# A change to a kernel

A Trainium2 kernel in Tile for eight cores. Each change is traced through the code before it is run; then its result is given, and at the end why.

## The inputs

From the reference program:

~~~python
kernel_name = 'mk_adj_resnorm_d4_adj_r2_918bee'
~~~

The reference program's inputs, by name, type and shape, before any split over the cores:

~~~text
x: bfloat16 [32, 256, 128]
adj: bfloat16 [32, 256, 256]
L0_gnn_W_t: bfloat16 [128, 128]
L0_gnn_b_t: bfloat16 [128]
L0_gnn_W_h: bfloat16 [128, 128]
L0_gnn_theta: bfloat16 [128, 128]
L1_gnn_eps: bfloat16 [1]
L1_gnn_W1: bfloat16 [128, 256]
L1_gnn_b1: bfloat16 [256]
L1_gnn_W2: bfloat16 [256, 128]
L1_gnn_b2: bfloat16 [128]
L2_gnn_w_se: bfloat16 [3, 128]
L2_gnn_b_se: bfloat16 [3]
L2_gnn_conv1_w: bfloat16 [128, 128, 1]
L2_gnn_bn1_g: bfloat16 [128]
L2_gnn_bn1_b: bfloat16 [128]
L2_gnn_bn1_m: bfloat16 [128]
L2_gnn_bn1_v: bfloat16 [128]
L2_gnn_conv2_w: bfloat16 [128, 128, 17]
L2_gnn_bn2_g: bfloat16 [128]
L2_gnn_bn2_b: bfloat16 [128]
L2_gnn_bn2_m: bfloat16 [128]
L2_gnn_bn2_v: bfloat16 [128]
L2_gnn_w_msg: bfloat16 [128, 128]
L2_gnn_b_msg: bfloat16 [128]
L2_gnn_w_ih: bfloat16 [384, 256]
L2_gnn_b_ih: bfloat16 [384]
L2_gnn_w_hh: bfloat16 [384, 128]
L2_gnn_b_hh: bfloat16 [384]
L3_gnn_W_q: bfloat16 [128, 128]
L3_gnn_W_k: bfloat16 [128, 128]
L3_gnn_W_v: bfloat16 [128, 128]
L3_gnn_W_e: bfloat16 [8, 1]
L3_gnn_W_o: bfloat16 [128, 128]
~~~

## The kernel

This version passes the check below. Parts that the changes do not touch are left out, as marked.

~~~python
import ml_dtypes
import numpy as np
from concourse import bass, mybir
from concourse.libnrt import ArmIdentity
from concourse.replica_groups import get_dma_mask_from_physical
BF = mybir.dt.bfloat16
F32 = mybir.dt.float32
ACT = mybir.ActivationFunctionType
ALU = mybir.AluOpType
AX = mybir.AxisListType
NBAT = 4
NB = 1
NG = NBAT // NB
W = NB * 256
NBLK = NB * 2
NEG = -1.0e30
LIMIT = 1.0e24
BOUND = 86.0
def input_shard_spec():
    c = ("core_a", "core_b", "hbm")
    return {"x": (c, None, None), "adj": (c, None, None)}
def _consts():
    bf = ml_dtypes.bfloat16
    eye = np.eye(128, dtype=np.float32)
    C = eye - 1.0 / 128
    J = np.full((128, 128), 1.0 / 128, np.float32)
# ... lines 27 to 34 left out
    big = np.concatenate([eye, C, J, I3, I2.reshape(128, 128), pm, blk], axis=1)
    return big.astype(bf)
def kernel(tc, ins, outs):
    nc = tc.nc
    out = outs[0]
    from contextlib import ExitStack
    es = ExitStack()
    with es:
        const = es.enter_context(tc.tile_pool(name="const", bufs=1))
        wk = es.enter_context(tc.tile_pool(name="wk", bufs=4))
        ps = es.enter_context(tc.tile_pool(name="ps", bufs=4, space=bass.MemoryType.PSUM))
        pS = es.enter_context(tc.tile_pool(name="pS", bufs=4, space=bass.MemoryType.PSUM))
        def ct(shape, dt, name):
            return const.tile(shape, dt, name=name, tag=name)
        turn = {"n": 0, "mix": True}
        def psum(name="p", dt=F32, big=None):
            n = 512 if dt == F32 else 1024
            if big is None:
                turn["n"] += 1
                big = turn["mix"] and turn["n"] % 8 < 4
            if big:
                return pS.tile([128, n], dt, name=name, tag="S")
            return ps.tile([128, n], dt, name=name, tag="p")
        mm = nc.tensor.matmul
        keep = tc.keep_in_program_order
        cst = ct([128, 770], BF, "cst")
        cdram = nc.inline_tensor(_consts(), name="cst_table")
# ... lines 62 to 68 left out
        btc = ct([128, 1], BF, "btc")
        ld = nc.sync.dma_start
        ldA = nc.scalar.dma_start
        ld(out=adj_sb[:, 0:1], in_=ar[:, 0:1])
# ... lines 73 to 79 left out
        ld(out=adj_sb[:, 2:4], in_=ar[:, 2:4])
        nc.gpsimd.dma_start(out=btc[:], in_=ins["L0_gnn_b_t"][:].rearrange("(d o) -> d o", o=1))
        every = [ct([128, 8, 256], BF, "every%d" % g) for g in range(NG)]
        chk = ct([128, NBAT], BF, "chk")
        chk1 = ct([1, NBAT], BF, "chk1")
        chk8 = ct([1, 8, NBAT], BF, "chk8")
        okt = ct([1, 1], mybir.dt.int32, "okt")
        mhalf = ct([128, NBAT * 2], F32, "mhalf")
        nc.vector.memset(mhalf[:], -0.5)
        warm = ct([128, 1], F32, "warm")
        nc.scalar.activation(out=warm[:], in_=mhalf[:, 0:1], func=ACT.Exp)
        VR = {}
        rows = ct([32, 128], BF, "rows")
# ... lines 93 to 131 left out
        ld(out=wmsg[:], in_=ins["L2_gnn_w_msg"][:, :])
        nc.gpsimd.dma_start(out=wih[:], in_=ins["L2_gnn_w_ih"][:, :].rearrange("(k p) d -> p k d", p=128))
        nc.gpsimd.dma_start(out=whh[:], in_=ins["L2_gnn_w_hh"][:, :].rearrange("(k p) d -> p k d", p=128))
        ld(out=bmsg[0:1, :], in_=ins["L2_gnn_b_msg"][:].rearrange("(o d) -> o d", o=1))
        ld(out=wq[:], in_=ins["L3_gnn_W_q"][:, :])
# ... lines 137 to 154 left out
        U = ct([128, NBAT * 2, 96], BF, "U")
        nc.vector.memset(U[:], 0.0)
        nc.vector.memset(U[:, :, 11:13], 1.0)
        nc.vector.memset(U[:, :, 41:43], 1.0)
        nc.vector.memset(BDv[:], 0.0)
        nc.vector.memset(BDv[0:64, :, :, :, 16:17], 1.0)
        nc.vector.memset(BDv[64:128, :, :, :, 33:34], 1.0)
        pm = ct([128, 2], F32, "pm")
        nc.vector.tensor_copy(out=pm[:], in_=pmb)
        adjT = ct([128, NBAT, 2, 256], BF, "adjT")
        mskT = ct([128, NBAT, 2, 256], BF, "mskT")
        AM = ct([128, NBAT, 2, 2, 256], BF, "AM")
        xT = ct([128, NBAT * 256], BF, "xT")
        def rsq(dst, src, eps, t=None):
            n = dst.shape[1]
            if t is None:
                t = wk.tile([128, n], F32, name="rq", tag="rq")[:]
            nc.vector.tensor_scalar(out=t, in0=src, scalar1=eps, scalar2=None, op0=ALU.add)
            nc.gpsimd.tensor_tensor(out=dst, in0=t, in1=mhalf[:, 0:n], op=ALU.pow)
        normb = ct([128, NBAT * 2], BF, "normb")
        degs = ct([128, NBAT * 2], F32, "degs")
        xs = ct([128, NBAT * 2, 128], BF, "xs")
        def prep(g):
            b0 = g * NB
            for b in range(b0, b0 + NB):
# ... lines 180 to 187 left out
                (nc.vector.tensor_copy if b < 2 else nc.scalar.copy)(
                    out=adjT[:, b].rearrange("p q n -> p (q n)"), in_=tp[:, 0:512])
            tp = psum("xt", BF)
            for k in range(NBLK):
                nc.tensor.transpose(tp[:, k * 128:(k + 1) * 128], x_sb[:, b0 + k // 2, k % 2, :], ident)
            nc.scalar.copy(out=xT[:, b0 * 256:b0 * 256 + W], in_=tp[:, 0:W])
            yield
            dp = psum("deg")
            for k in range(NBLK):
                for q in range(2):
                    mm(dp[:, k:k + 1], adjT[:, b0 + k // 2, q, (k % 2) * 128:(k % 2 + 1) * 128], ones[:, 0:1],
                       start=q == 0, stop=q == 1)
            rsq(normb[:, b0 * 2:b0 * 2 + NBLK], dp[:, 0:NBLK], 1e-6, degs[:, b0 * 2:b0 * 2 + NBLK])
            yield
        def prep_mask():
            keep(nc.vector.tensor_scalar(
                out=mskT[:], in0=adjT[:], scalar1=0.0, scalar2=NEG, op0=ALU.is_equal, op1=ALU.mult))
            for h in range(2):
                nc.sync.dma_start(out=AM[0:64, :, :, h, :], in_=adjT[h * 64:(h + 1) * 64])
                nc.sync.dma_start(out=AM[64:128, :, :, h, :], in_=mskT[h * 64:(h + 1) * 64])
        cols = ct([128, 32], F32, "cols")
        hb = ct([128, 8], F32, "hb")
        w_hn = ct([128, 128], BF, "w_hn")
        w2c = ct([128, 2, 128], BF, "w2c")
        I1 = ct([128, 128], BF, "I1")
        b2c = ct([128, 1], F32, "b2c")
        def prep_w0():
            nc.vector.tensor_scalar(out=hb[:, 0:1], in0=btc[:], scalar1=0.5, scalar2=None, op0=ALU.mult)
            nc.vector.tensor_scalar(out=w_hn[:], in0=w_h[:], scalar1=-1.0, scalar2=None, op0=ALU.mult)
        def col(nme, k=0):
            c = VR[nme] + k
            return cols[:, c:c + 1]
        def prep_w1():
            tp = psum("vt", BF)
            nc.tensor.transpose(tp[:, 0:32], rows[:], ident[0:32, 0:32])
            nc.vector.tensor_copy(out=cols[:], in_=tp[:, 0:32])
            sm = wk.tile([128, 2], F32, name="sm", tag="sm")
            keep(nc.vector.tensor_reduce(out=sm[:], in_=w2[:], axis=AX.X, op=ALU.add))
            nc.vector.tensor_scalar(out=sm[:], in0=sm[:], scalar1=1.0 / 128, scalar2=None, op0=ALU.mult)
            for k in range(2):
                nc.vector.tensor_scalar(out=w2c[:, k, :], in0=w2[:, k, :], scalar1=sm[:, k:k + 1], scalar2=None, op0=ALU.subtract)
            e1 = wk.tile([128, 1], F32, name="e1", tag="e1")
            keep(nc.vector.tensor_scalar(out=e1[:], in0=eps_b[:], scalar1=1.0, scalar2=None, op0=ALU.add))
            nc.vector.tensor_scalar(out=I1[:], in0=ident, scalar1=e1[:], scalar2=None, op0=ALU.mult)
            b2b = wk.tile([128, 1], BF, name="b2b", tag="b2b")
            nc.vector.tensor_copy(out=b2b[:], in_=col("L1_gnn_b2"))
            p = psum("b2")
            mm(p[:, 0:1], Cc, b2b[:], start=True, stop=True)
            nc.vector.tensor_copy(out=b2c[:], in_=p[:, 0:1])
# ... lines 237 to 245 left out
        def prep_w2a():
            g_, b_, m_, v_ = (cols[:, VR["L2_gnn_bn1_" + z]:VR["L2_gnn_bn1_" + z] + 2] for z in "gbmv")
            rs = wk.tile([128, 2], F32, name="rs", tag="rs")
            rsq(rs[:], v_, 1e-5)
            nc.vector.tensor_tensor(out=bnv[:, 0:2], in0=rs[:], in1=g_, op=ALU.mult)
            t = wk.tile([128, 2], F32, name="rt", tag="rt")
            nc.vector.tensor_tensor(out=t[:], in0=m_, in1=bnv[:, 0:2], op=ALU.mult)
            nc.vector.tensor_tensor(out=bnv[:, 2:4], in0=b_, in1=t[:], op=ALU.subtract)
            nc.vector.tensor_scalar(out=c1s[:], in0=c1w[:], scalar1=bnv[:, 0:1], scalar2=None, op0=ALU.mult)
            nc.vector.tensor_copy(out=seT[:], in_=cols[:, VR["w_se"]:VR["w_se"] + 3])
            bi, bh = VR["L2_gnn_b_ih"], VR["L2_gnn_b_hh"]
            t = wk.tile([128, 2], F32, name="gt", tag="gt")
            nc.vector.tensor_tensor(out=t[:], in0=cols[:, bi:bi + 2], in1=cols[:, bh:bh + 2], op=ALU.add)
            nc.vector.tensor_scalar(out=gb[:, 0:2], in0=t[:], scalar1=0.5, scalar2=None, op0=ALU.mult)
            nc.vector.tensor_scalar(out=gb[:, 3:4], in0=cols[:, bh + 2:bh + 3], scalar1=0.5, scalar2=None, op0=ALU.mult)
            nc.vector.tensor_copy(out=gb[:, 2:3], in_=cols[:, bi + 2:bi + 3])
        def tr_into(srcs, dst_flat, scale=None, eng=None):
            n = len(srcs)
            for s in range(0, n, 8):
                m = min(8, n - s)
                tp = psum("wt", BF)
                for k in range(m):
                    nc.tensor.transpose(tp[:, k * 128:(k + 1) * 128], srcs[s + k], ident)
                dst = dst_flat[:, s * 128:(s + m) * 128]
                if scale is not None:
                    nc.scalar.activation(out=dst, in_=tp[:, 0:m * 128], func=ACT.Copy, scale=scale)
                else:
                    (eng or nc.vector.tensor_copy)(out=dst, in_=tp[:, 0:m * 128])
        def prep_w2b():
            tr_into([c1w_s[:] for c1w_s in (c1s,)], c1T[:])
            tr_into([wmsg[:]], wmT[:])
            c2f = c2T[:].rearrange("i t o -> i (t o)")
            for lo in range(0, 17, 4):
                hi = min(17, lo + 4)
                tr_into([c2w[:, :, t] for t in range(lo, hi)], c2f[:, lo * 128:hi * 128])
                yield
            nc.vector.tensor_tensor(out=c2s[:], in0=c2T[:, 0:16:2, :], in1=c2T[:, 1:17:2, :], op=ALU.add)
            for c in range(2):
                tr_into([wih[:, g, c * 128:(c + 1) * 128] for g in range(3)],
                        wiT[:, c].rearrange("i g o -> i (g o)"))
                yield
            tr_into([whh[:, g, :] for g in range(2)], whT[:, 0:2].rearrange("i g o -> i (g o)"))
            tr_into([whh[:, 2, :]], whT[:, 2], scale=0.5)
            yield
        wqT = ct([128, 128], BF, "wqT")
# ... lines 291 to 293 left out
        WB = ct([128, 4, 128], BF, "WB")
# ... lines 295 to 298 left out
        def prep_w3():
            tr_into([wq[:]], wqT0[:], scale=0.25)
            tr_into([wkk[:]], wkT[:])
            tr_into([wv[:]], wvT[:])
            p = psum("wo")
            mm(p[:, 0:128], wo[:], Cc, start=True, stop=True)
            nc.vector.tensor_copy(out=woT[:], in_=p[:, 0:128])
            yield
            Gs = []
            for w_, nm in ((wqT0, "gq"), (wkT, "gk")):
                p = psum(nm)
                mm(p[:, 0:128], w_[:], w_[:], start=True, stop=True)
                G = wk.tile([128, 128], BF, name=nm, tag=nm)
                nc.vector.tensor_tensor(out=G[:], in0=p[:, 0:128], in1=blk, op=ALU.mult)
                Gs.append(G)
            yield
            p = psum("gt")
            mm(p[:, 0:128], Gs[0][:], Gs[1][:], start=True, stop=True)
            mm(p[:, 128:256], Gs[1][:], Gs[0][:], start=True, stop=True)
            T = wk.tile([128, 256], BF, name="gT", tag="gT")
            nc.scalar.copy(out=T[:], in_=p[:, 0:256])
            yield
            p = psum("gt2")
            mm(p[:, 0:128], T[:, 128:256], T[:, 0:128], start=True, stop=True)
            jT = wk.tile([128, 128], BF, name="jk", tag="jk")
            ssT = wk.tile([128, 1], BF, name="ssT", tag="ssT")
            with nc.allow_low_precision("a bound with margin"):
                nc.scalar.activation(out=jT[:], in_=p[:, 0:128], func=ACT.Square, accum_out=ssT[:])
            yield
            md = wk.tile([128, 2], F32, name="md", tag="md")
            nc.vector.tensor_reduce(out=md[:, 0:1], in_=we[:], axis=AX.X, op=ALU.max, apply_absolute_value=True)
            nc.vector.tensor_reduce(out=md[:, 1:2], in_=degs[:], axis=AX.X, op=ALU.max)
            nc.vector.tensor_tensor(out=md[:, 0:1], in0=md[:, 0:1], in1=md[:, 1:2], op=ALU.mult)
            p = psum("gh")
            mm(p[:, 0:1], blk, ssT[:], start=True, stop=True)
            hs8 = wk.tile([128, 1], F32, name="hs8", tag="hs8")
            nc.vector.tensor_copy(out=hs8[:], in_=p[:, 0:1])
            nc.gpsimd.tensor_tensor(out=hs8[:], in0=hs8[:], in1=eighth[:], op=ALU.pow)
            yield
            nc.vector.scalar_tensor_tensor(out=hs8[:], in0=hs8[:], scalar=128.0, in1=md[:, 0:1],
                                           op0=ALU.mult, op1=ALU.add)
            okp = wk.tile([128, 1], BF, name="okp", tag="okp")
            nc.vector.tensor_scalar(out=okp[:], in0=hs8[:], scalar1=BOUND, scalar2=None, op0=ALU.is_le)
            yield
            p = psum("ga")
            mm(p[:, 0:1], ones[:], okp[:], start=True, stop=True)
            fl = wk.tile([128, 1], F32, name="fl", tag="fl")
            nc.vector.tensor_scalar(out=fl[:], in0=p[:, 0:1], scalar1=127.5, scalar2=None, op0=ALU.is_ge)
            nc.vector.tensor_scalar(out=pen[:], in0=fl[:], scalar1=-1.0e30, scalar2=1.0e30, op0=ALU.mult, op1=ALU.add)
            nc.vector.tensor_scalar(out=wqT[:], in0=wqT0[:], scalar1=fl[:], scalar2=None, op0=ALU.mult)
            wes = wk.tile([128, 8], BF, name="wes", tag="wes")
            nc.vector.tensor_scalar(out=wes[:], in0=we[:], scalar1=fl[:], scalar2=None, op0=ALU.mult)
            yield
            nc.gpsimd.tensor_tensor(
                out=WB[0:64].rearrange("k g (a j) -> k g a j", a=2),
                in0=I2[0:64].rearrange("k (a j) -> k a j", a=2).unsqueeze(1).broadcast_to([64, 4, 2, 64]),
                in1=wes[0:64].rearrange("k (g a) -> k g a", a=2).unsqueeze(3).broadcast_to([64, 4, 2, 64]),
                op=ALU.mult)
            nc.gpsimd.tensor_copy(out=WB[64:128], in_=I2[64:128].unsqueeze(1).broadcast_to([64, 4, 128]))
        def bslice(g):
            return range(g * NB, (g + 1) * NB)
        def lnN(c_ps, dst, nm):
            ss = wt([128, NBLK], F32, "ss" + nm)
            junk = wt([128, 128], BF, "jk")
            for k in range(NBLK):
                nc.scalar.activation(out=junk[:], in_=c_ps[:, k * 128:(k + 1) * 128], func=ACT.Square,
                                     scale=float(128 ** -0.5), accum_out=ss[:, k:k + 1])
            yield
            rs = wt([128, NBLK], F32, "rsn")
            rsq(rs[:], ss[:], 1e-5)
            yield
            nc.vector.tensor_tensor(
                out=dst, in0=c_ps[:, 0:W].rearrange("p (k d) -> p k d", d=128),
                in1=rs[:].unsqueeze(2).broadcast_to([128, NBLK, 128]), op=ALU.mult)
        st = {}
        def wt(shape, dt, nm):
            return wk.tile(shape, dt, name=nm, tag=nm)
        def rowscale(rs):
            rb = psum("rb")
            for k in range(NBLK):
                mm(rb[:, k * 128:(k + 1) * 128], rs[:, k:k + 1].broadcast_to([128, 128]), ident, start=True, stop=True)
            return rb
        def L0(g):
            b0 = g * NB
            gs = slice(b0 * 256, b0 * 256 + W)
            nc.vector.tensor_tensor(
                out=xs[:, b0 * 2:b0 * 2 + NBLK, :], in0=x_sb[:, b0:b0 + NB].rearrange("p b q d -> p (b q) d"),
# ... lines 386 to 390 left out
            ap_ = psum("agg")
            for i, b in enumerate(bslice(g)):
                for q in range(2):
                    mm(ap_[:, i * 256:(i + 1) * 256], xs[:, b * 2 + q, :], adjT[:, b, q, :], start=q == 0, stop=q == 1)
            yield
            hs = wt([128, W], BF, "hs")
# ... lines 397 to 400 left out
            t = wt([128, W], BF, "t0")
            nc.scalar.activation(out=t[:], in_=lg[:, 0:W], func=ACT.Tanh, scale=0.5, bias=hb[:, 0:1])
            yield
            gt = wt([128, W], BF, "g0")
# ... lines 405 to 408 left out
            Q = psum("Q")
            mm(Q[:, 0:W], w_hn[:], xT[:, gs], start=True, stop=False)
            mm(Q[:, 0:W], theta[:], hs[:], start=False, stop=True)
            yield
            u = wt([128, W], BF, "u0")
# ... lines 414 to 418 left out
            rl = wt([128, W], BF, "rl")
            nc.scalar.activation(out=rl[:], in_=o[:], func=ACT.Relu, scale=-1.0)
            ex = wt([128, W], BF, "ex")
            nc.scalar.activation(out=ex[:], in_=rl[:], func=ACT.Exp, scale=-1.0)
            xo = wt([128, W], BF, "xo")
            nc.gpsimd.tensor_tensor(out=xo[:], in0=xT[:, gs], in1=o[:], op=ALU.add)
            yield
            c = psum("c0")
            for k in range(NBLK):
                s = slice(k * 128, (k + 1) * 128)
                for j, tt in enumerate((xo, rl, ex)):
                    mm(c[:, s], tt[:, s], Cc, start=j == 0, stop=j == 2)
            x1 = wt([128, NBLK, 128], BF, "x1")
            yield
            yield from lnN(c, x1[:], "0")
            st["x1", g] = x1
            yield
        def lnT(c, x_out, bias, eps, nm):
            sq = wt([128, W], BF, "sq")
            nc.scalar.activation(out=sq[:], in_=c[:, 0:W], func=ACT.Square, bias=bias if bias is not None else 0.0)
            csb = wt([128, W], BF, "csb")
            if bias is None:
                nc.scalar.copy(out=csb[:], in_=c[:, 0:W])
            else:
                nc.scalar.activation(out=csb[:], in_=c[:, 0:W], func=ACT.Identity, bias=bias)
            yield
            vp = psum("var")
# ... lines 446 to 454 left out
        def L1(g):
            x1 = st["x1", g]
            hp = psum("h1")
            first = True
            for i, b in enumerate(bslice(g)):
                cs = slice(i * 256, (i + 1) * 256)
                mm(hp[:, cs], x1[:, i * 2, :], adjT[:, b, 0, :], start=first, stop=False, skip_group_check=True)
                first = False
                mm(hp[:, cs], x1[:, i * 2 + 1, :], adjT[:, b, 1, :], start=False, stop=False, skip_group_check=True)
                for q in range(2):
                    k = i * 2 + q
                    mm(hp[:, k * 128:(k + 1) * 128], x1[:, k, :], I1[:], start=False, stop=True, skip_group_check=True)
            yield
            hT = wt([128, W], BF, "hT")
# ... lines 469 to 471 left out
            for k in range(2):
                up = psum("u1")
                mm(up[:, 0:W], w1[:, k * 128:(k + 1) * 128], hT[:], start=True, stop=True)
                if k == 0:
                    nc.scalar.activation(out=uT[:, k, :], in_=up[:, 0:W], func=ACT.Relu, bias=col("L1_gnn_b1", k))
                else:
                    nc.vector.tensor_scalar(out=uT[:, k, :], in0=up[:, 0:W], scalar1=col("L1_gnn_b1", k), scalar2=0.0,
                                            op0=ALU.add, op1=ALU.max)
            yield
            c = psum("c1")
            mm(c[:, 0:W], w2c[:, 0, :], uT[:, 0, :], start=True, stop=False, skip_group_check=True)
            mm(c[:, 0:W], w2c[:, 1, :], uT[:, 1, :], start=False, stop=False, skip_group_check=True)
            for k in range(NBLK):
                mm(c[:, k * 128:(k + 1) * 128], x1[:, k, :], ident, start=False, stop=True, skip_group_check=True)
            x2 = wt([128, W], BF, "x2T")
            yield from lnT(c, x2[:], b2c[:], 1e-5, "1")
            st["x2", g] = x2
            yield
        def L2(g):
# ... lines 491 to 494 left out
            nc.scalar.activation(
                out=h1p[:, b0:b0 + NB, :, 4:132],
                in_=p[:, 0:W].rearrange("c (b q p) -> c b q p", b=NB, q=2),
                func=ACT.Relu, bias=bnv[:, 2:3])
            k0 = b0 * 2
            sp = psum("s")
# ... lines 501 to 505 left out
            def two(c0, step, w):
                return Ug[:, :, c0:c0 + 2 * step].rearrange("p k (r c) -> p k r c", r=2)[:, :, :, 0:w]
            qh = wt([128, NBLK], F32, "qh")
            nc.scalar.copy(out=two(32, 6, 3), in_=spv.unsqueeze(2).broadcast_to([128, NBLK, 2, 3]))
# ... lines 510 to 540 left out
            LT = wt([16, W], BF, "LT")
            RT = wt([16, W], BF, "RT")
# ... lines 543 to 545 left out
            A = wt([128, NB, 2, 256], BF, "A")
# ... lines 547 to 556 left out
            for k in range(NBLK):
                s = slice(k * 128, (k + 1) * 128)
                mm(mp[:, s], x2[:, s], wmT[:], start=True, stop=False)
                mm(mp[:, s], ones[:], bmsg[:], start=False, stop=True)
            yield
            msg = wt([128, NBLK, 128], BF, "msg")
# ... lines 563 to 581 left out
            def gate(gi, with_h, with_i):
                p = psum("g%d" % gi)
                terms = []
                if with_h:
                    terms.append((whT[:, gi, :], x2))
                if with_i:
                    terms += [(wiT[:, 0, gi, :], xc), (wiT[:, 1, gi, :], xn)]
                for j, (w_, x_) in enumerate(terms):
                    mm(p[:, 0:W], w_, x_[:], start=j == 0, stop=j == len(terms) - 1)
                return p
            yield
            pr = gate(0, True, True)
            yield
            tr = wt([128, W], BF, "tr")
            nc.scalar.activation(out=tr[:], in_=pr[:, 0:W], func=ACT.Tanh, scale=0.5, bias=gb[:, 0:1])
            yield
            ph = gate(2, True, False)
            yield
            phb = wt([128, W], BF, "u0")
            nc.scalar.activation(out=phb[:], in_=ph[:, 0:W], func=ACT.Identity, bias=gb[:, 3:4])
            yield
            pn = gate(2, False, True)
            v = wt([128, W], F32, "vv")
            nc.vector.scalar_tensor_tensor(out=v[:], in0=tr[:], scalar=1.0, in1=phb[:], op0=ALU.add, op1=ALU.mult)
# ... lines 606 to 609 left out
            nn = wt([128, W], BF, "nn")
            nc.scalar.activation(out=nn[:], in_=w_[:], func=ACT.Tanh, bias=gb[:, 2:3])
            yield
            df = wt([128, W], BF, "df")
            nc.vector.tensor_tensor(out=df[:], in0=x2[:], in1=nn[:], op=ALU.subtract)
            pz = gate(1, True, True)
            tz = wt([128, W], BF, "tz")
            nc.scalar.activation(out=tz[:], in_=pz[:, 0:W], func=ACT.Tanh, scale=0.5, bias=gb[:, 1:2])
            yield
            f2 = wt([128, W], BF, "f2")
            nc.vector.tensor_tensor(out=f2[:], in0=tz[:], in1=df[:], op=ALU.mult)
            yield
            c = psum("c2")
            mm(c[:, 0:W], I3, x2[:], start=True, stop=False)
            mm(c[:, 0:W], Cc, nn[:], start=False, stop=False)
            mm(c[:, 0:W], Cc, f2[:], start=False, stop=True)
            x3 = wt([128, W], BF, "x3T")
            yield from lnT(c, x3[:], None, 4e-5, "2")
            st["x3", g] = x3
            yield
        def project(g, x3, Ob):
            tp = psum("ot", BF)
            for k in range(NBLK):
                nc.tensor.transpose(tp[:, k * 128:(k + 1) * 128], Ob[:, k, :], ident)
            yield
            OT = wt([128, W], BF, "OT")
            nc.vector.tensor_copy(out=OT[:], in_=tp[:, 0:W])
            yield
            c = psum("c3")
            for k in range(NBLK):
                s = slice(k * 128, (k + 1) * 128)
                mm(c[:, s], OT[:, s], woT[:], start=True, stop=False)
                mm(c[:, s], x3[:, s], ident, start=False, stop=True)
            yield
            yield from lnN(c, y_of(g), "3")
        def L3(g):
            b0 = g * NB
# ... lines 647 to 649 left out
            yield
            qT = wt([128, W], BF, "qT")
            nc.vector.tensor_copy(out=qT[:], in_=qp[:, 0:W])
            yield
            kp = psum("k")
# ... lines 655 to 672 left out
            yield
            Ob = wt([128, NBLK, 128], BF, "Ob")
            for i, b in enumerate(bslice(g)):
                op_ = psum("o")
                first = True
                pend = None
                def pv(u):
                    nonlocal first
                    PT, qj = u
                    for gx in range(4):
                        for qi in range(2):
                            for h in range(2):
                                mm(op_[:, (qi * 4 + gx) * 34:(qi * 4 + gx) * 34 + 34],
                                   PT[:, gx, h, qi * 128:(qi + 1) * 128],
                                   BDv[:, b, qj * 2 + h, gx, :],
                                   start=first, stop=(qj == 1 and h == 1), skip_group_check=True)
                                first = False
                for qj in range(2):
                    PT = wt([128, 4, 2, 256], BF, "PT")
                    for gp in range(2):
                        S = [psum("S%d" % gg, big=True) for gg in range(2)]
                        for gg in range(2):
                            mm(S[gg][:], WB[:, gp * 2 + gg, :], AM[:, b, qj].rearrange("p h n -> p (h n)"),
                               start=True, stop=False, skip_group_check=True)
                        for h in range(2):
                            for gg in range(2):
                                gx = gp * 2 + gg
                                ks = slice(gx * 32, gx * 32 + 32)
                                mm(S[gg][:, h * 256:(h + 1) * 256],
                                   BDk[ks, i * 4 + qj * 2 + h].rearrange("p a j -> p (a j)"),
                                   qT[ks, i * 256:(i + 1) * 256],
                                   start=False, stop=True, skip_group_check=True, tile_position=(gx * 32, 0))
                        for gg in range(2):
                            nc.scalar.activation(out=PT[:, gp * 2 + gg].rearrange("p h n -> p (h n)"), in_=S[gg][:],
                                                 func=ACT.Exp)
                        if gp == 0:
                            yield
                    yield
                    if pend is not None:
                        pv(pend)
                        yield
                    pend = (PT, qj)
                yield
                pv(pend)
                yield
# ... lines 718 to 724 left out
                if b == NBAT - 1:
                    agree()
                nc.vector.tensor_tensor(
                    out=Ob[:, i * 2:(i + 1) * 2, :].rearrange("p q (h d) -> p (q h) d", d=16),
                    in0=ov[:, :, 0:16], in1=rc[:].broadcast_to([128, 16, 16]), op=ALU.mult)
            yield
            yield from project(g, x3, Ob)
            yield
        def slow_L3():
            hm = wt([128, 8], F32, "hm")
            nc.vector.tensor_reduce(out=hm[:], in_=ident.rearrange("p (h d) -> p h d", d=16), axis=AX.X, op=ALU.add)
            wef = wt([128, 8], F32, "wef")
            nc.vector.tensor_copy(out=wef[:], in_=we[:])
            for b in range(NBAT):
                x3 = st["x3", b]
                qT = wt([128, 256], BF, "qT")
                kT = wt([128, 256], BF, "kT")
                for w_, d_ in ((wqT0, qT), (wkT, kT)):
                    p = psum("qk")
                    mm(p[:, 0:256], w_[:], x3[:], start=True, stop=True)
                    nc.vector.tensor_copy(out=d_[:], in_=p[:, 0:256])
                vN = wt([128, 2, 128], BF, "vN")
                p = psum("v")
                for k in range(2):
                    mm(p[:, k * 128:(k + 1) * 128], x3[:, k * 128:(k + 1) * 128], wvT[:], start=True, stop=True)
                nc.vector.tensor_copy(out=vN[:].rearrange("p k d -> p (k d)"), in_=p[:, 0:256])
                Ob = wt([128, 2, 128], BF, "Ob")
                adjN = [adj_sb[:, b, qi * 256:(qi + 1) * 256].rearrange("p (m q) -> p q m", q=2) for qi in range(2)]
                neg = wt([128, 2, 2, 128], F32, "neg")
                for qi in range(2):
                    nc.vector.tensor_scalar(out=neg[:, qi], in0=adjN[qi], scalar1=0.0, scalar2=NEG,
                                            op0=ALU.is_equal, op1=ALU.mult)
                for h in range(8):
                    kh = wt([128, 256], BF, "kh")
                    nc.vector.tensor_scalar(out=kh[:], in0=kT[:], scalar1=hm[:, h:h + 1], scalar2=None, op0=ALU.mult)
                    for qi in range(2):
                        p = psum("S")
                        mm(p[:, 0:256], qT[:, qi * 128:(qi + 1) * 128], kh[:], start=True, stop=True)
                        sc = wt([128, 2, 128], F32, "sc")
                        nc.vector.scalar_tensor_tensor(
                            out=sc[:], in0=adjN[qi], scalar=wef[:, h:h + 1],
                            in1=p[:, 0:256].rearrange("p (q m) -> p q m", q=2), op0=ALU.mult, op1=ALU.add)
                        nc.vector.tensor_tensor(out=sc[:], in0=sc[:], in1=neg[:, qi], op=ALU.add)
                        mx = wt([128, 1], F32, "mx")
                        nc.vector.tensor_reduce(out=mx[:], in_=sc[:], axis=AX.XY, op=ALU.max)
                        nc.vector.tensor_scalar(out=mx[:], in0=mx[:], scalar1=-1.0, scalar2=None, op0=ALU.mult)
                        P = wt([128, 256], BF, "P")
                        l = wt([128, 1], F32, "l")
                        nc.scalar.activation(out=P[:], in_=sc[:].rearrange("p q m -> p (q m)"), func=ACT.Exp,
                                             bias=mx[:], accum_out=l[:])
                        nc.vector.reciprocal(out=l[:], in_=l[:])
                        tp = psum("PT", BF)
                        for k in range(2):
                            nc.tensor.transpose(tp[:, k * 128:(k + 1) * 128], P[:, k * 128:(k + 1) * 128], ident)
                        PTs = wt([128, 2, 128], BF, "PTs")
                        nc.vector.tensor_copy(out=PTs[:].rearrange("p k m -> p (k m)"), in_=tp[:, 0:256])
                        o = psum("o")
                        for k in range(2):
                            mm(o[:, 0:16], PTs[:, k, :], vN[:, k, h * 16:(h + 1) * 16], start=k == 0, stop=k == 1)
                        nc.vector.tensor_scalar(out=Ob[:, qi, h * 16:(h + 1) * 16], in0=o[:, 0:16], scalar1=l[:],
                                                scalar2=None, op0=ALU.mult)
                for _ in project(b, x3, Ob):
                    pass
        y_sb = ct([128, NBAT * 256], BF, "y_sb")
        def y_of(b):
            return y_sb[:, b * 256:(b + 1) * 256].rearrange("p (k d) -> p k d", d=128)
        orr = out[:, :, :].rearrange("(r b) (p q) d -> p r b (q d)", b=NBAT, q=2)
        link = {}
        place = {a.logical: a.pa for a in (ArmIdentity(k, n=128) for k in range(128))}
        def send(g):
            cc = link["cc"]
            nc.sync.dma_start(out=orr[:, 0:1, g, :], in_=y_sb[:, g * 256:(g + 1) * 256].unsqueeze(1))
            for arm in tc.SwitchCoreId([mybir.EngineType.Pool, mybir.EngineType.SP], n=128):
                rank = arm.logical % 8
                if rank == 0:
                    cc.wait_entry_barrier(synchronizes=[every[g][:]])
                    total = sum(mask(arm.logical + r).bit_count() for r in range(1, 8))
                    cc.wait_inc(cc.sems[g], total, acquire=[every[g][:]])
                    nc.sync.dma_start(out=orr[:, 1:8, g, :], in_=every[g][:, 1:8, :])
                else:
                    to = place[arm.logical - rank]
                    cc.remote_dma(every[g][:, rank, :], y_sb[:, g * 256:(g + 1) * 256], remote_sem=cc.sems[g],
                                  pid=to.pnc, routing_id=to.rid, dma_engine_mask=mask(arm.logical))
        def mask(logical):
            return get_dma_mask_from_physical(place[logical].phys, place[logical - logical % 8].phys)
        def resend(g):
            cc = link["cc"]
            inc = cc.remote_dma_broadcast_einops(every[g][:], y_sb[:, g * 256:(g + 1) * 256],
                                                 remote_sem=cc.sems[g], repeat="R p f -> S p R f")
            cc.wait_inc(cc.sems[g], inc, acquire=[every[g][:]])
            nc.sync.dma_start(out=orr[:, :, g, :], in_=every[g][:])
        def agree():
            cc = link["cc"]
            fp = psum("fp")
            mm(fp[0:1, 0:NBAT], ones[:, 0:1], chk[:], start=True, stop=True)
            nc.vector.tensor_scalar(out=chk1[:], in0=fp[0:1, 0:NBAT], scalar1=pen[0:1, :], scalar2=None, op0=ALU.add)
            inc = cc.remote_dma_broadcast_einops(chk8[:], chk1[:], remote_sem=cc.sems[NG], repeat="R p f -> S p R f")
            cc.wait_inc(cc.sems[NG], inc, acquire=[chk8[:]])
            tot = wt([1, 1], F32, "tot")
            nc.vector.tensor_reduce(out=tot[:], in_=chk8[:], axis=AX.XY, op=ALU.add)
            nc.vector.tensor_scalar(out=okt[:], in0=tot[:], scalar1=LIMIT, scalar2=None, op0=ALU.is_le)
        def thread(g):
            yield from prep(g)
            if g == 0:
                prep_w0()
            yield from L0(g)
            yield from L1(g)
            yield from L2(g)
            yield from L3(g)
            send(g)
        def weights():
            prep_w1()
            yield
            prep_w2a()
            yield
            yield from prep_w2b()
            yield from prep_w3()
            yield
            prep_mask()
        ths = [thread(g) for g in range(NG)]
        wth = weights()
        E = mybir.EngineType
        START = (0, 1, 2, 3)
        JOINT = 26
        LAG = (0, 3, 6, 9)
        WSTART = 10
        ev = []
        for g in range(NG):
            for k in range(120):
                ev.append((k + START[g] + (0 if k < JOINT else LAG[g]), g))
        for k in range(20):
            ev.append((WSTART + k, 9))
        ev.sort()
        def run(lo, hi):
            for t, g in ev:
                if lo <= t < hi:
                    turn["mix"] = t < MIX
                    next(wth if g == 9 else ths[g], None)
        REGION = 0
        MIX = 44
        with tc.collective(replica_groups=[list(range(8))], shared_outs=[e[:] for e in every] + [chk8[:]], sems=NG + 1) as cc:
# ... lines 866 to 868 left out
            run(REGION, 1000)
        turn["mix"] = False
        ok = nc.values_load(okt[0:1, 0:1], min_val=0, max_val=1)
        with tc.If(ok == 0):
# ... lines 873 to 878 left out
~~~

## The check

Each version is built for the chip and then run in the instruction-level simulator with its race detector on. The run must end, and the outputs must be finite and agree with the reference within bounds. A version can fail by a data race, a semaphore race, a deadlock, NaN or inf, wrong values, a read of memory that it has not written, or a refusal by the build. The simulator fills memory that was never written with NaN and refuses most reads of bytes that still belong to an earlier tile. Tile gives a tile its slot at its first write; tiles of one tag take their slots in the order in which the code first writes them, while other ready work may be reordered; a deadlock over slots is found when the kernel is built.

## Change 1, to the kernel above

~~~diff
--- before.py
+++ after.py
@@ -14,6 +14,7 @@
 W = NB * 256
 NBLK = NB * 2
 NEG = -1.0e30
+FACTOR = (0,)
 LIMIT = 1.0e24
 BOUND = 86.0
 def input_shard_spec():
@@ -42,6 +43,7 @@
     with es:
         const = es.enter_context(tc.tile_pool(name="const", bufs=1))
         wk = es.enter_context(tc.tile_pool(name="wk", bufs=4))
+        wk2 = es.enter_context(tc.tile_pool(name="wk2", bufs=1))
         ps = es.enter_context(tc.tile_pool(name="ps", bufs=4, space=bass.MemoryType.PSUM))
         pS = es.enter_context(tc.tile_pool(name="pS", bufs=4, space=bass.MemoryType.PSUM))
         def ct(shape, dt, name):
@@ -164,6 +166,12 @@
         adjT = ct([128, NBAT, 2, 256], BF, "adjT")
         mskT = ct([128, NBAT, 2, 256], BF, "mskT")
         AM = ct([128, NBAT, 2, 2, 256], BF, "AM")
+        NF = len(FACTOR)
+        adup = ct([128, NF, 2, 2, 256], BF, "adup")
+        mdup = ct([128, NF, 2, 2, 256], BF, "mdup")
+        EF = ct([128, NF, 4, 2, 2, 256], BF, "EF")
+        wcol = ct([128, 4], F32, "wcol")
+        nc.gpsimd.memset(EF[:, :, 0, 0, 0, 0:1], 0.0)
         xT = ct([128, NBAT * 256], BF, "xT")
         def rsq(dst, src, eps, t=None):
             n = dst.shape[1]
@@ -199,12 +207,28 @@
                        start=q == 0, stop=q == 1)
             rsq(normb[:, b0 * 2:b0 * 2 + NBLK], dp[:, 0:NBLK], 1e-6, degs[:, b0 * 2:b0 * 2 + NBLK])
             yield
+        def dup():
+            for u, b in enumerate(FACTOR):
+                for h in range(2):
+                    for a in range(2):
+                        nc.sync.dma_start(out=adup[a * 64:(a + 1) * 64, u, :, h, :], in_=adjT[h * 64:(h + 1) * 64, b])
         def prep_mask():
             keep(nc.vector.tensor_scalar(
                 out=mskT[:], in0=adjT[:], scalar1=0.0, scalar2=NEG, op0=ALU.is_equal, op1=ALU.mult))
             for h in range(2):
                 nc.sync.dma_start(out=AM[0:64, :, :, h, :], in_=adjT[h * 64:(h + 1) * 64])
                 nc.sync.dma_start(out=AM[64:128, :, :, h, :], in_=mskT[h * 64:(h + 1) * 64])
+        def edges():
+            for u in range(NF):
+                keep(nc.vector.tensor_scalar(out=mdup[:, u], in0=adup[:, u], scalar1=0.0, scalar2=None,
+                                             op0=ALU.not_equal))
+            yield
+            for u in range(NF):
+                for gx in range(4):
+                    print("EDGE", gx)
+                    nc.scalar.activation(out=EF[:, u, gx], in_=adup[:, u], func=ACT.Exp, scale=wcol[:, gx:gx + 1])
+                    nc.gpsimd.tensor_tensor(out=EF[:, u, gx], in0=EF[:, u, gx], in1=mdup[:, u], op=ALU.mult)
+                    yield
         cols = ct([128, 32], F32, "cols")
         hb = ct([128, 8], F32, "hb")
         w_hn = ct([128, 128], BF, "w_hn")
@@ -308,46 +332,48 @@
             for w_, nm in ((wqT0, "gq"), (wkT, "gk")):
                 p = psum(nm)
                 mm(p[:, 0:128], w_[:], w_[:], start=True, stop=True)
-                G = wk.tile([128, 128], BF, name=nm, tag=nm)
+                G = wk2.tile([128, 128], BF, name=nm, tag=nm)
                 nc.vector.tensor_tensor(out=G[:], in0=p[:, 0:128], in1=blk, op=ALU.mult)
                 Gs.append(G)
             yield
             p = psum("gt")
             mm(p[:, 0:128], Gs[0][:], Gs[1][:], start=True, stop=True)
             mm(p[:, 128:256], Gs[1][:], Gs[0][:], start=True, stop=True)
-            T = wk.tile([128, 256], BF, name="gT", tag="gT")
+            T = wk2.tile([128, 256], BF, name="gT", tag="gT")
             nc.scalar.copy(out=T[:], in_=p[:, 0:256])
             yield
             p = psum("gt2")
             mm(p[:, 0:128], T[:, 128:256], T[:, 0:128], start=True, stop=True)
-            jT = wk.tile([128, 128], BF, name="jk", tag="jk")
-            ssT = wk.tile([128, 1], BF, name="ssT", tag="ssT")
+            jT = wk2.tile([128, 128], BF, name="jk", tag="jk")
+            ssT = wk2.tile([128, 1], BF, name="ssT", tag="ssT")
             with nc.allow_low_precision("a bound with margin"):
                 nc.scalar.activation(out=jT[:], in_=p[:, 0:128], func=ACT.Square, accum_out=ssT[:])
             yield
-            md = wk.tile([128, 2], F32, name="md", tag="md")
+            md = wk2.tile([128, 2], F32, name="md", tag="md")
             nc.vector.tensor_reduce(out=md[:, 0:1], in_=we[:], axis=AX.X, op=ALU.max, apply_absolute_value=True)
             nc.vector.tensor_reduce(out=md[:, 1:2], in_=degs[:], axis=AX.X, op=ALU.max)
             nc.vector.tensor_tensor(out=md[:, 0:1], in0=md[:, 0:1], in1=md[:, 1:2], op=ALU.mult)
             p = psum("gh")
             mm(p[:, 0:1], blk, ssT[:], start=True, stop=True)
-            hs8 = wk.tile([128, 1], F32, name="hs8", tag="hs8")
+            hs8 = wk2.tile([128, 1], F32, name="hs8", tag="hs8")
             nc.vector.tensor_copy(out=hs8[:], in_=p[:, 0:1])
             nc.gpsimd.tensor_tensor(out=hs8[:], in0=hs8[:], in1=eighth[:], op=ALU.pow)
             yield
             nc.vector.scalar_tensor_tensor(out=hs8[:], in0=hs8[:], scalar=128.0, in1=md[:, 0:1],
                                            op0=ALU.mult, op1=ALU.add)
-            okp = wk.tile([128, 1], BF, name="okp", tag="okp")
+            okp = wk2.tile([128, 1], BF, name="okp", tag="okp")
             nc.vector.tensor_scalar(out=okp[:], in0=hs8[:], scalar1=BOUND, scalar2=None, op0=ALU.is_le)
             yield
             p = psum("ga")
             mm(p[:, 0:1], ones[:], okp[:], start=True, stop=True)
-            fl = wk.tile([128, 1], F32, name="fl", tag="fl")
+            fl = wk2.tile([128, 1], F32, name="fl", tag="fl")
             nc.vector.tensor_scalar(out=fl[:], in0=p[:, 0:1], scalar1=127.5, scalar2=None, op0=ALU.is_ge)
             nc.vector.tensor_scalar(out=pen[:], in0=fl[:], scalar1=-1.0e30, scalar2=1.0e30, op0=ALU.mult, op1=ALU.add)
             nc.vector.tensor_scalar(out=wqT[:], in0=wqT0[:], scalar1=fl[:], scalar2=None, op0=ALU.mult)
-            wes = wk.tile([128, 8], BF, name="wes", tag="wes")
+            wes = wk2.tile([128, 8], BF, name="wes", tag="wes")
             nc.vector.tensor_scalar(out=wes[:], in0=we[:], scalar1=fl[:], scalar2=None, op0=ALU.mult)
+            for a in range(2):
+                nc.vector.tensor_copy(out=wcol[a * 64:(a + 1) * 64], in_=wes[a * 64:(a + 1) * 64, a:8:2])
             yield
             nc.gpsimd.tensor_tensor(
                 out=WB[0:64].rearrange("k g (a j) -> k g a j", a=2),
@@ -373,6 +399,8 @@
         st = {}
         def wt(shape, dt, nm):
             return wk.tile(shape, dt, name=nm, tag=nm)
+        def wt2(shape, dt, nm):
+            return wk2.tile(shape, dt, name="slow_" + nm, tag="slow_" + nm)
         def rowscale(rs):
             rb = psum("rb")
             for k in range(NBLK):
@@ -692,6 +720,8 @@
                     for gp in range(2):
                         S = [psum("S%d" % gg, big=True) for gg in range(2)]
                         for gg in range(2):
+                            if b in FACTOR:
+                                break
                             mm(S[gg][:], WB[:, gp * 2 + gg, :], AM[:, b, qj].rearrange("p h n -> p (h n)"),
                                start=True, stop=False, skip_group_check=True)
                         for h in range(2):
@@ -701,10 +731,16 @@
                                 mm(S[gg][:, h * 256:(h + 1) * 256],
                                    BDk[ks, i * 4 + qj * 2 + h].rearrange("p a j -> p (a j)"),
                                    qT[ks, i * 256:(i + 1) * 256],
-                                   start=False, stop=True, skip_group_check=True, tile_position=(gx * 32, 0))
+                                   start=b in FACTOR, stop=True, skip_group_check=True,
+                                   tile_position=(gx * 32, 0))
                         for gg in range(2):
                             nc.scalar.activation(out=PT[:, gp * 2 + gg].rearrange("p h n -> p (h n)"), in_=S[gg][:],
                                                  func=ACT.Exp)
+                        if b in FACTOR:
+                            print("USE", b, gp, qj)
+                            pt = PT[:, gp * 2:gp * 2 + 2]
+                            nc.vector.tensor_tensor(out=pt, in0=pt, in1=EF[:, FACTOR.index(b), gp * 2:gp * 2 + 2, qj],
+                                                    op=ALU.mult)
                         if gp == 0:
                             yield
                     yield
@@ -731,52 +767,52 @@
             yield from project(g, x3, Ob)
             yield
         def slow_L3():
-            hm = wt([128, 8], F32, "hm")
+            hm = wt2([128, 8], F32, "hm")
             nc.vector.tensor_reduce(out=hm[:], in_=ident.rearrange("p (h d) -> p h d", d=16), axis=AX.X, op=ALU.add)
-            wef = wt([128, 8], F32, "wef")
+            wef = wt2([128, 8], F32, "wef")
             nc.vector.tensor_copy(out=wef[:], in_=we[:])
             for b in range(NBAT):
                 x3 = st["x3", b]
-                qT = wt([128, 256], BF, "qT")
-                kT = wt([128, 256], BF, "kT")
+                qT = wt2([128, 256], BF, "qT")
+                kT = wt2([128, 256], BF, "kT")
                 for w_, d_ in ((wqT0, qT), (wkT, kT)):
                     p = psum("qk")
                     mm(p[:, 0:256], w_[:], x3[:], start=True, stop=True)
                     nc.vector.tensor_copy(out=d_[:], in_=p[:, 0:256])
-                vN = wt([128, 2, 128], BF, "vN")
+                vN = wt2([128, 2, 128], BF, "vN")
                 p = psum("v")
                 for k in range(2):
                     mm(p[:, k * 128:(k + 1) * 128], x3[:, k * 128:(k + 1) * 128], wvT[:], start=True, stop=True)
                 nc.vector.tensor_copy(out=vN[:].rearrange("p k d -> p (k d)"), in_=p[:, 0:256])
-                Ob = wt([128, 2, 128], BF, "Ob")
+                Ob = wt2([128, 2, 128], BF, "Ob")
                 adjN = [adj_sb[:, b, qi * 256:(qi + 1) * 256].rearrange("p (m q) -> p q m", q=2) for qi in range(2)]
-                neg = wt([128, 2, 2, 128], F32, "neg")
+                neg = wt2([128, 2, 2, 128], F32, "neg")
                 for qi in range(2):
                     nc.vector.tensor_scalar(out=neg[:, qi], in0=adjN[qi], scalar1=0.0, scalar2=NEG,
                                             op0=ALU.is_equal, op1=ALU.mult)
                 for h in range(8):
-                    kh = wt([128, 256], BF, "kh")
+                    kh = wt2([128, 256], BF, "kh")
                     nc.vector.tensor_scalar(out=kh[:], in0=kT[:], scalar1=hm[:, h:h + 1], scalar2=None, op0=ALU.mult)
                     for qi in range(2):
                         p = psum("S")
                         mm(p[:, 0:256], qT[:, qi * 128:(qi + 1) * 128], kh[:], start=True, stop=True)
-                        sc = wt([128, 2, 128], F32, "sc")
+                        sc = wt2([128, 2, 128], F32, "sc")
                         nc.vector.scalar_tensor_tensor(
                             out=sc[:], in0=adjN[qi], scalar=wef[:, h:h + 1],
                             in1=p[:, 0:256].rearrange("p (q m) -> p q m", q=2), op0=ALU.mult, op1=ALU.add)
                         nc.vector.tensor_tensor(out=sc[:], in0=sc[:], in1=neg[:, qi], op=ALU.add)
-                        mx = wt([128, 1], F32, "mx")
+                        mx = wt2([128, 1], F32, "mx")
                         nc.vector.tensor_reduce(out=mx[:], in_=sc[:], axis=AX.XY, op=ALU.max)
                         nc.vector.tensor_scalar(out=mx[:], in0=mx[:], scalar1=-1.0, scalar2=None, op0=ALU.mult)
-                        P = wt([128, 256], BF, "P")
-                        l = wt([128, 1], F32, "l")
+                        P = wt2([128, 256], BF, "P")
+                        l = wt2([128, 1], F32, "l")
                         nc.scalar.activation(out=P[:], in_=sc[:].rearrange("p q m -> p (q m)"), func=ACT.Exp,
                                              bias=mx[:], accum_out=l[:])
                         nc.vector.reciprocal(out=l[:], in_=l[:])
                         tp = psum("PT", BF)
                         for k in range(2):
                             nc.tensor.transpose(tp[:, k * 128:(k + 1) * 128], P[:, k * 128:(k + 1) * 128], ident)
-                        PTs = wt([128, 2, 128], BF, "PTs")
+                        PTs = wt2([128, 2, 128], BF, "PTs")
                         nc.vector.tensor_copy(out=PTs[:].rearrange("p k m -> p (k m)"), in_=tp[:, 0:256])
                         o = psum("o")
                         for k in range(2):
@@ -835,12 +871,15 @@
         def weights():
             prep_w1()
             yield
+            dup()
             prep_w2a()
             yield
             yield from prep_w2b()
             yield from prep_w3()
             yield
             prep_mask()
+            yield
+            yield from edges()
         ths = [thread(g) for g in range(NG)]
         wth = weights()
         E = mybir.EngineType
~~~

### Trace

1. Hunks in order.
 - `FACTOR = (0,)`: a new constant, so NF is 1.
 - Pool `wk2` with bufs=1.
 - New const tiles `adup`, `mdup` ([128,1,2,2,256] BF), `EF` ([128,1,4,2,2,256] BF) and `wcol` ([128,4] F32), and a GpSimd memset of `EF[:, :, 0, 0, 0, 0:1]`.
 - `dup()`: four DMAs adjT → adup. `edges()`: mdup, then EF.
 - prep_w3: tags gq, gk, gT, jk, ssT, md, hs8, okp, fl, wes move from wk to wk2, and `wcol` is written.
 - `wt2`: the helper for wk2 with "slow_" tags.
 - L3: for b in FACTOR the WB/AM matmul is skipped, the score matmul takes start=True, and PT is multiplied by EF.
 - slow_L3: its own tiles go to `wt2`.
 - `weights()`: `dup()` before prep_w2a, and a yield and `edges()` after prep_mask.

2. Space. Per partition, adup and mdup are 1*2*2*256*2 = 2048 bytes each, EF is 8192 and wcol 16, about 12 KiB together. In exchange, tags that had four slots in wk have one in wk2. The largest slow ones, neg (2048 bytes) and sc (1024), go from 4 slots to 1. Not every tag shrinks away, since qT and Ob keep their fast use in wk. The complete total depends on omitted allocations, and no overflow is shown.

3. Do single slots in wk2 deadlock? In prep_w3 each tag is allocated once: gq and gk are distinct names, so `Gs[0]` and `Gs[1]` have different slots. In slow_L3, `slow_sc` is rewritten per qi. The last reader of one sc is the Exp into P, which needs `slow_P`, and the previous P is read only by transposes that precede in the code. `slow_PTs` is last read by matmuls into o, also earlier. Each tile's readers come before the next first write of its tag, so no cycle appears.

4. `dup()`. It sits in the second call of weights, at t = 11. adjT for b=0 is written in `prep(0)`, at the start of thread 0, which starts at t = 0. Source `adjT[h*64:(h+1)*64, b]` is [64,2,256] and the destination `adup[a*64:(a+1)*64, u, :, h, :]` is [64,2,256]. a in 0,1 and h in 0,1 cover the whole of adup. All bytes are written, and the partition step is in dim 0 on both sides. Tile orders the DMAs after the copy to adjT.

5. `wcol`. For a=0 it takes `wes[0:64, 0:8:2]`, four columns; for a=1 `wes[64:128, 1:8:2]`, four columns. Both halves are written, one start partition per instruction. The layout matches WB's `(g a)` split. F32 [P,1] is a legal scale operand for ScalarE.

6. PSUM flags in L3. With the WB matmul gone, does start=True for h=0 and then h=1 destroy the first half? Each writes 256 fp32 columns of one 2 KiB bank. The Trainium skill's PSUM page states that first_mm clears bits, not data, over the bank and written quadrants. h=1 clears the bits of h=0, but no later matmul adds to h=0's columns, so its data stand. S[0] and S[1] are different tiles, hence different banks, and the two row tiles (gx*32) do not share one. This closes.

7. The product `pt * EF[:, 0, gp*2:gp*2+2, qj]`: pt is [128,2,2,256] and the EF slice is [128,2,2,256]. Both are BF in SBUF and start at partition 0, so they are in the same quadrant. The in-place write is elementwise at equal addresses. Shapes and engine are legal.

8. Who writes EF before this read? Two places: the memset (one element per partition, at gx=0, q=0, h=0, n=0), and the gx loop of `edges()`. `edges` is a generator driven only by `yield from edges()` in `weights()`, which `run` advances by `next(wth ...)`. The count of those calls is `for k in range(20): ev.append((WSTART + k, 9))`, so 20 calls at t = 10 to 29. The diff leaves this line as it is.

9. Count the yields of weights.
 - After prep_w1: 1. After dup and prep_w2a: 2.
 - prep_w2b: `range(0, 17, 4)` gives lo = 0, 4, 8, 12, 16, five yields: 3 to 7. Two for c: 8, 9. The last: 10.
 - prep_w3: after woT 11, after Gs 12, after gT 13, after jT/ssT 14, after hs8 15, after okp 16, after wes/wcol 17. The WB instructions run in call 18 and stop at the yield in weights: 18.
 - prep_mask runs in call 19, stopping at the new yield: 19.
 - Call 20 enters edges, emits the mdup `tensor_scalar` for u=0 and stops at its first yield: 20.

10. Is that count consistent with the passing version? There, 18 yields precede prep_mask, so call 19 emits it and ends the generator; call 20 gets the default None. 20 calls were one more than needed. The new version needs call 21 for gx=0, 22 for gx=1, 23 for gx=2 and 24 for gx=3. None of these calls is in `ev`. `run(REGION, 1000)` covers t from 0 to 999 but cannot add events. So the ScalarE Exp into EF and the GpSimd multiply are never emitted on the printed path.

11. Could an omitted line finish the generator? Lines 866 to 868 precede `run`, and 873 to 878 lie in the `If` after it; they are not printed. Draining wth before `run` would disturb the whole schedule, and draining it in the `If` would come after L3's use. The printed driver is `run` alone.

12. Does L3 for b=0 reach its multiply? Thread 0 has 120 calls, and the branch `if b in FACTOR` is true for b=0, so it is emitted for qj=0,1 and gp=0,1. For gp=0, qj=0 it reads EF gx 0 and 1, q=0: 2*2*256 = 1024 elements per partition, of which exactly one was written (0.0). For gp=1 it reads gx 2 and 3, of which none was written. EF is a const tile with its own slot, given by the memset, so the tile exists and the build has an earlier write to the tile; its remaining bytes have never been written.

13. Effect. The simulator's fill there is NaN. NaN times exp(score) goes into PT, then through `pv` into op_ and the output of batch 0. The memset neither covers the region nor would give right values. This holds in every schedule, since the writers are absent rather than late.

14. Remaining places. mdup is written in call 20 but unread, which is harmless. AM and mskT are still produced, and the other batches keep the WB path with start=False. The slow path's moved tiles are all written before they are read.

15. Weighing. The one certain fault is the read of EF in L3 for b=0, whose four writing steps lie beyond the 20 scheduled calls of weights. It is first met as a read of never-written SBUF, with NaN as the consequence. No race, slot cycle or illegal operand was found ahead of it. The forecast is a failure by reading unwritten memory, with NaN as the nearest alternative description.

Verdict before the run: it reads memory that it has not written, or goes out of bounds (chance of passing: 3 in 100).

### Result

The version read memory that it had not written, or went out of bounds.

~~~text
concourse.bass_interp.WorkerFailure: Worker process crashed during simulation: 1 (exit code 1), 2 (exit code 1), 3 (exit code 1), 4 (exit code 1), 5 (exit code 1), 6 (exit code 1), 7 (exit code 1), 8 (exit code 1)
Worker 1 raised RuntimeError: Attempt to read data for sbuf tensor EF_203 (id: 49) accessed memory that's partially uninitialized
(The other workers' errors are in this exception's `raised`, and on stderr.)
~~~

## Trying a fix

Steps 8 to 10 and 12 of the trace already found this fault: `EF_203` is the const tile `EF`, and "partially uninitialized" matches its lone memset element. `range(20)` must become `range(24)`, which emits all four writers at t = 30 to 33.

~~~diff
--- before.py
+++ after.py
@@ -892,6 +892,6 @@
             for k in range(120):
                 ev.append((k + START[g] + (0 if k < JOINT else LAG[g]), g))
-        for k in range(20):
-            ev.append((WSTART + k, 9))
+            for k in range(24):
+                ev.append((WSTART + k, 9))
         ev.sort()
         def run(lo, hi):
~~~

Calls 21 to 24 emit the Exp and the product for gx 0 to 3, covering every element of EF. They must precede the multiply of thread 0. Its printed yields alone place that at t = 28 or later; yields in the left-out lines likely push it well past 33. The count of thread 0 is the main risk. No tile is added and no PSUM turn changes. Rounding of the factored BF product remains untested but seems mild. Chance of passing: 87 in 100.

The patched version passed the check.

The patch does more than its text says: it also indents the loop into `for g in range(NG)`, so it appends 4 * 24 = 96 events, four calls of `wth` at each t from 10 to 33. Calls 21 to 24, which emit the four steps of `edges()`, therefore come at t = 15, not at t = 30 to 33, and call 25 ends the generator at t = 16. The printed yields alone put thread 0's multiply at t = 28 or later, so the order in the version that ran does not rest on the left-out yields. Its `psum` turns do change, because the steps of `weights()` that call `psum` are emitted between other steps of the threads than before. The patch cures the fault, and it also moves all of `weights()` after its first call earlier in the emission order. The run does not test an unindented `range(24)`, with one call per t, for which the guess that the multiply comes after t = 33 would matter. The patched version was not run on a chip. "all four writers" should be four steps of two writing instructions each. With the loop left outside `for g`, a longer `FACTOR` would need `range(20 + 4 * NF)`.

## Why change 1 failed

The rule comes from the code: a generator emits only as far as it is called, and a write that is never emitted cannot be ordered by Tile. Before the change 19 calls sufficed, and L3 for b=0 took its mask from `AM`, emitted in call 19. A chip would be harmed: b=0's probabilities would be multiplied by leftover SBUF bytes, apart from the one element per partition that the memset writes (not run).

The trace in hindsight. Steps 8 to 10 and 12 decided it, and the recount agrees. Step 13 is false where it carries NaN into `PT` and on to batch 0's output, but the simulator refused the read itself, so no NaN flowed on; step 15 repeats this where it gives NaN as the consequence. Step 2's space total rested on omitted allocations; the build reaching simulation settles that space and slots did not refuse the failing version, and the patched version adds no tile. Step 11 rested partly on left-out lines; both results are consistent with it.

To carry over. When a change appends yields to a generator that a fixed event list advances, count the yields up to the new writers against the calls in that list, with the indentation of the loop that makes them, and see that those calls come before the readers are emitted; a one-element memset of the buffer does not cover what its readers take.
